# A change to a kernel

A Trainium2 kernel in Tile for eight cores. Each change is traced through the code before it is run; then its result is given, and at the end why.

## The inputs

From the reference program:

~~~python
kernel_name = 'mk_prb_d2_jaxref_r4_c83c49'
~~~

The reference program's inputs, by name, type and shape, before any split over the cores:

~~~text
L0_attn_x: bfloat16 [4, 2048, 256]
L0_attn_Wa: bfloat16 [256, 256]
L0_attn_Wx: bfloat16 [256, 256]
L0_attn_ba: bfloat16 [256]
L0_attn_bx: bfloat16 [256]
L0_attn_Lam: bfloat16 [256]
L0_ffn_Wq: bfloat16 [256, 1024]
L0_ffn_bq: bfloat16 [1024]
L0_ffn_Wk: bfloat16 [256, 1024]
L0_ffn_bk: bfloat16 [1024]
L0_ffn_Wv: bfloat16 [256, 1024]
L0_ffn_bv: bfloat16 [1024]
L0_ffn_Wr: bfloat16 [256, 16]
L0_ffn_br: bfloat16 [16]
L0_ffn_Wo: bfloat16 [256, 256]
L0_ffn_bo: bfloat16 [256]
L1_attn_W_q: bfloat16 [256, 256]
L1_attn_b_q: bfloat16 [256]
L1_attn_W_k: bfloat16 [256, 256]
L1_attn_b_k: bfloat16 [256]
L1_attn_W_v: bfloat16 [256, 256]
L1_attn_b_v: bfloat16 [256]
L1_attn_W_o: bfloat16 [256, 256]
L1_attn_b_o: bfloat16 [256]
L1_ffn_W_r: bfloat16 [256, 256]
L1_ffn_W_k: bfloat16 [256, 256]
L1_ffn_W_v: bfloat16 [256, 256]
L1_ffn_mu_r: bfloat16 [256]
L1_ffn_mu_k: bfloat16 [256]
~~~

## The kernel

This version passes the check below. Parts that the changes do not touch are left out, as marked.

~~~python
import math
from contextlib import ExitStack
import numpy as np
from concourse import bass, mybir
from concourse.masks import make_identity
F32 = mybir.dt.float32
BF = mybir.dt.bfloat16
I32 = mybir.dt.int32
U32 = mybir.dt.uint32
AF = mybir.ActivationFunctionType
OP = mybir.AluOpType
ds = bass.ds
LN8 = math.log(8.0)
def input_shard_spec():
    return {
        "L0_attn_x": (("core_a", "core_b"), None, None),
        "L0_attn_Wa": (None, "hbm"),
        "L0_attn_Wx": (None, "hbm"),
        "L0_attn_ba": ("hbm",),
        "L0_attn_bx": ("hbm",),
        "L0_attn_Lam": ("hbm",),
    }
SUM_MAX = 1e25
N_SUMS = 32 + 128
def kernel(tc, ins, outs):
    nc = tc.nc
    pid = nc.partition_id()
    masks = mask_tensors(nc)
    ins = {k: v[tuple(slice(None) for _ in v.shape)] for k, v in ins.items()}
    unsafe = emit(tc, ins, outs[0], pid, masks, False)
    with tc.If(unsafe > 0):
        emit(tc, ins, outs[0], pid, masks, True)
def mask_tensors(nc):
    mask_np = np.zeros((2, 128, 64), np.float32)
    jj_, cc_ = np.meshgrid(np.arange(64), np.arange(64), indexing="ij")
    for p_ in range(2):
        mask_np[p_, :64] = jj_ <= cc_
        mask_np[p_, 64:] = (jj_ <= cc_) if p_ == 1 else (jj_ < cc_)
    me_np = np.zeros((128, 2), np.float32)
    for e_ in range(2):
        me_np[:, e_] = np.where((np.arange(128) // 16) % 2 == e_, 0.25, 0.0)
    far_np = np.zeros((2, 128, 2, 2, 64), np.float32)
    q_, k_ = np.meshgrid(np.arange(128), np.arange(128), indexing="ij")
    for p_ in range(2):
        for b_ in range(2):
            seen = (k_ < q_) | ((k_ == q_) & (b_ <= p_))
            far_np[p_, :, :, b_, :] = np.where(seen, 0.0, -1e30).reshape(128, 2, 64)
    mask_d = nc.inline_tensor(mask_np)
    me_d = nc.inline_tensor(me_np)
    far_d = nc.inline_tensor(far_np.reshape(2, 128, 256))
    return mask_d, me_d, far_d
def emit(tc, ins, out, pid, masks, safe):
    nc = tc.nc
    V, S, G, PE = nc.vector, nc.scalar, nc.gpsimd, nc.tensor
    mask_d, me_d, far_d = masks
    par = pid % 2
    b2 = (pid // 2) * 2
    partner = b2 + (1 - par)
    with ExitStack() as es:
        cp = es.enter_context(tc.sbuf_pool(name="const", bufs=1))
        ap_ = es.enter_context(tc.sbuf_pool(name="act", bufs=1))
        wp = es.enter_context(tc.sbuf_pool(name="work", bufs=2))
        pp = es.enter_context(tc.psum_pool(name="ps", bufs=1))
        s_es = ExitStack()
        es.callback(s_es.close)
        s_pool = [s_es.enter_context(tc.psum_pool(name="psS0", bufs=3)), 0,
                  s_es.enter_context(tc.sbuf_pool(name="pP0", bufs=1))]
        def psS():
            return s_pool[0].tile([128, 2, 512], F32, name="S", tag="S", bufs=3)
        def psS1():
            return s_pool[0].tile([128, 3, 512], F32, name="S1", tag="S1", bufs=2)
        def tileP():
            if s_pool[1]:
                return s_pool[2].tile([128, 3, 512], BF, name="P1", tag="P1", bufs=2 if safe else 6)
            return s_pool[2].tile([128, 2, 512], BF, name="P", tag="P", bufs=5 if safe else 9)
        def switch_spool():
            s_es.close()
            s_pool[1] = 1
            s_pool[0] = s_es.enter_context(tc.psum_pool(name="psS1", bufs=2, reuse_waits="tile"))
            s_pool[2] = s_es.enter_context(tc.sbuf_pool(name="pP1", bufs=1, reuse_waits="tile"))
        def psA():
            return pp.tile([128, 512], F32, name="acc", tag="acc", bufs=1)
        def psM(shape=(128, 512), dt=F32):
            return pp.tile(list(shape), dt, name="m", tag="m", bufs=1)
        ET = mybir.EngineType
        ms = ExitStack()
        es.callback(ms.close)
        ms.enter_context(tc.manual_schedule(engines={ET.PE, ET.Activation, ET.DVE}))
        PB = 7
        x_all = ap_.tile([128, 2, 8, 256], BF, name="x_all")
# ... lines 91 to 94 left out
        identf = cp.tile([128, 128], F32, name="identf")
        make_identity(nc, identf[:])
        ident = cp.tile([128, 128], BF, name="ident")
        V.tensor_copy(ident[:], identf[:])
        ones = cp.tile([128, 128], BF, name="ones")
        G.memset(ones[:], 1.0)
        onesf = cp.tile([128, 128], F32, name="onesf")
        G.memset(onesf[:], 1.0)
        quarter = cp.tile([128, 1], F32, name="quarter")
        G.memset(quarter[:], 0.25)
        wz = wp.tile([128, 512], BF, name="wz", tag="ts0", bufs=3)
# ... lines 106 to 109 left out
        eps = cp.tile([128, 1], F32, name="eps")
        G.memset(eps[:], 1e-5)
        rsum = cp.tile([128, N_SUMS], F32, name="rsum")
        dum = cp.tile([128, 1], F32, name="dum")
        S.activation(dum[:], eps[:], AF.Sqrt)
        hl8 = cp.tile([128, 1], F32, name="hl8")
        G.memset(hl8[:], -0.5 * LN8)
        def load(eng, name, shape, src, dt=BF):
            t = cp.tile(shape, dt, name="c_" + name)
            eng.dma_start(out=t[:], in_=src)
            return t
# ... lines 121 to 125 left out
        rgc = cp.tile([128, 3], BF, name="rgc")
# ... lines 127 to 130 left out
        Wqkv = ap_.tile([128, 3, 2, 1024], BF, name="Wqkv", tag="ev")
# ... lines 132 to 137 left out
        b3 = ap_.tile([1, 3, 1024], BF, name="b3", tag="t6")
# ... lines 139 to 149 left out
        c1b = cp.tile([128, 5, 2], BF, name="c1b")
# ... lines 151 to 154 left out
        me = load(G, "me", [128, 2], me_d[:, :], F32)
        if safe:
            far = load(G, "far", [128, 256], far_d[ds(par, 1), :, :].rearrange("o p c -> p (o c)"), F32)
        def newton_rstd(var, n):
            v = wp.tile([128, n], F32, name="nr_v", tag="nr_v%d" % n)
            G.tensor_scalar(v[:], var, 1e-5, None, OP.add)
            ti = wp.tile([128, n], I32, name="nr_t", tag="nr_t%d" % n)
            V.tensor_scalar(ti[:], v[:].bitcast(I32), 1, None, OP.logical_shift_right)
            y = wp.tile([128, n], F32, name="nr_y", tag="nr_y%d" % n)
            V.tensor_scalar(y[:].bitcast(I32), ti[:], -1.0, 1597463007.0, OP.mult, OP.add)
            G.tensor_scalar(v[:], v[:], -0.5, None, OP.mult)
            a = wp.tile([128, n], F32, name="nr_a", tag="nr_a%d" % n)
# ... lines 167 to 172 left out
        ab = cp.tile([128, 3], F32, name="ab")
        am = cp.tile([128, 1], F32, name="am")
        wrf = cp.tile([128, 2, 16], F32, name="wrf")
        G.tensor_copy(wrf[:], Wr[:])
        G.tensor_scalar(ab[:], rgc[:], 0.5, None, OP.mult)
        xnT = ap_.tile([128, 2, 2, 1024], BF, name="xnT", tag="t_xnT")
        xn = ap_.tile([128, 2, 8, 256], BF, name="xn", tag="t_xn")
        mv = cp.tile([128, 2, 8, 2], F32, name="mv")
        ssq = cp.tile([128, 5, 2], F32, name="ssq")
        junk = wp.tile([128, 256], BF, name="junk", tag="ts2", bufs=3)
# ... lines 183 to 186 left out
        for n in range(8):
            for t in range(2):
                if (t, n) not in on_act:
                    st = wp.tile([128, 6], F32, name="bn", tag="bn", bufs=4)
# ... lines 191 to 193 left out
        m2 = cp.tile([128, 5], F32, name="m2")
# ... lines 195 to 199 left out
        sd = cp.tile([128, 16], F32, name="sd")
        S.activation(sd[:].rearrange("p (t n) -> p t n", t=2), mv[:, :, :, 1], AF.Sqrt, bias=eps[:])
        rs = cp.tile([128, 16], F32, name="rs")
        V.reciprocal(rs[:], sd[:])
        nmr = cp.tile([128, 16], F32, name="nmr")
# ... lines 205 to 208 left out
        for t in range(2):
            for n0 in (0, 4):
                for n in range(n0, n0 + 4):
                    j = t * 8 + n
                    if n in (1, 4, 6):
                        S.activation(xn[:, t, n, :], x_all[:, t, n, :], AF.Identity, bias=nmr[:, j:j + 1],
                                     scale=rs[:, j:j + 1])
                    else:
                        V.tensor_scalar(xn[:, t, n, :], x_all[:, t, n, :], mv[:, t, n, 0:1], rs[:, j:j + 1],
                                        OP.subtract, OP.mult)
        S.activation(am[:], ab[:, 2:3], AF.Tanh)
        for t in range(2):
            for n0 in (0, 4):
                tp = s_pool[0].tile([128, 2, 4, 128], BF, name="tpS", tag="S", bufs=3)
# ... lines 223 to 230 left out
                if n0 == 0:
                    S.copy(dst, tp[:])
                else:
                    V.tensor_copy(dst, tp[:])
        tha = ap_.tile([128, 2, 1024], F32, name="tha", tag="b8a")
        thu = ap_.tile([128, 2, 2, 1024], BF, name="thu", tag="b8d")
        sqbt = ap_.tile([128, 2, 2048], BF, name="sqbt", tag="b8e")
        thx, u = thu[:, 0], thu[:, 1]
        sq, bt = sqbt[:, 0, :], sqbt[:, 1, :]
        atat = ap_.tile([128, 2, 2048], F32, name="atat", tag="b16")
        at, at2 = atat[:, 0, :], atat[:, 1, :]
        def gate(W, o, bi, t):
            ps = psS()
            for h in range(2):
                for k in range(2):
                    PE.matmul(ps[:, h, :], lhsT=W[:, k, :], rhs=xnT[:, k, t, h * 512:(h + 1) * 512],
                              start=(k == 0), stop=(k == 1))
            S.activation(o[:, t, :], ps[:].rearrange("p a b -> p (a b)"), AF.Tanh, bias=ab[:, bi:bi + 1], scale=0.5)
        G.tensor_scalar(am[:], am[:], 0.5, 0.5, OP.mult, OP.add)
        G.tensor_scalar(am[:], am[:], 1.0, None, OP.min)
        xm = cp.tile([128, 2], F32, name="xm")
        V.tensor_copy(xm[:], xm_ps[:, 0:2])
# ... lines 253 to 255 left out
        rt = cp.tile([1, 64], F32, name="rt")
# ... lines 257 to 260 left out
        idx = cp.tile([1, 8], U32, name="idx")
        V.max_index(idx[:], l8, lg)
        V.tensor_scalar(rt[:, 24:25], l8[:, 0:1], -1.0, None, OP.mult)
        e16 = cp.tile([1, 16], F32, name="e16")
# ... lines 265 to 267 left out
        Wqs = cp.tile([128, 2, 4, 64], BF, name="Wqs")
        Wks = cp.tile([128, 2, 4, 64], BF, name="Wks")
        Wvs = cp.tile([128, 2, 4, 64], BF, name="Wvs")
        bsr = cp.tile([1, 3, 4, 64], BF, name="bsr")
# ... lines 272 to 302 left out
        gb = cp.tile([128, 12], F32, name="gb")
# ... lines 304 to 306 left out
        g2 = cp.tile([128, 2], F32, name="g2")
# ... lines 308 to 310 left out
        bvg = cp.tile([128, 2], BF, name="bvg")
        V.tensor_tensor(bvg[:], bsel[:, 2, :], gall[:, 4:6], OP.mult)
        c1 = cp.tile([128, 5, 2], F32, name="c1")
        G.tensor_copy(c1[:], c1b[:])
        QT = ap_.tile([128, 2, 1024], BF, name="QT")
        KT = ap_.tile([128, 2, 2048], BF, name="KT")
        V0 = ap_.tile([128, 16, 256], BF, name="V0")
        def projQ(pr, hlist=(0, 1)):
            for h in hlist:
                ps = psM()
                for k in range(2):
                    PE.matmul(ps[:], lhsT=Wqs[:, k, 2 * pr:2 * pr + 2, :].rearrange("p a b -> p (a b)"),
                              rhs=xnT[:, k, ds(par, 1), h * 512:(h + 1) * 512], start=(k == 0), stop=(k == 1))
                V.tensor_scalar(QT[:, pr, h * 512:(h + 1) * 512], ps[:], bsel[:, 0, pr:pr + 1], g2[:, pr:pr + 1],
                                OP.add, OP.mult)
        def projK(pr, q, ps=None):
            ps = psM() if ps is None else ps
            for k in range(2):
                PE.matmul(ps[:], lhsT=Wks[:, k, 2 * pr:2 * pr + 2, :].rearrange("p a b -> p (a b)"),
                          rhs=xnT[:, k, q // 2, (q % 2) * 512:(q % 2 + 1) * 512], start=(k == 0), stop=(k == 1))
            V.tensor_scalar(KT[:, pr, q * 512:(q + 1) * 512], ps[:], bsel[:, 1, pr:pr + 1], None, OP.add)
        def projV(kt0):
            ps = psM((128, 2, 256))
            for q in range(2):
                kt = kt0 + q
                for k in range(2):
                    PE.matmul(ps[:, q, :], lhsT=xnT[:, k, kt // 8, (kt % 8) * 128:(kt % 8 + 1) * 128],
                              rhs=Wvs[:, k, :, :].rearrange("p a b -> p (a b)"), start=(k == 0), stop=(k == 1))
            V.tensor_copy(V0[:, kt0:kt0 + 2, :], ps[:])
# ... lines 340 to 362 left out
        wide("V", 0, 0)
        V.tensor_scalar(at_tv, tha[:], 1.0, am[:], OP.min, OP.mult)
        G.tensor_tensor(at2, at, at, OP.mult)
        for t in range(2):
# ... lines 367 to 369 left out
        yt = ap_.tile([128, 2048], BF, name="yt", tag="t6")
        yown = ap_.tile([128, 1024], BF, name="yown")
        yrec = ap_.tile([128, 1024], BF, name="yrec")
        ytv = yt[:].rearrange("p (i two) -> p two i", two=2)
        RG = [list(range(8))]
        def bcast(ev, mine, rep):
            with tc.collective(replica_groups=RG, shared_outs=[ev], sems=1) as cc:
                (recv,) = cc.sems
                cc.remote_dma_broadcast_einops(ev, mine, remote_sem=recv, repeat=rep)
                cc.wait_inc(recv, 16, acquire=[ev])
        L = {}
        def rg_sqrt():
            S.activation(sq, at2, AF.Sqrt, bias=quarter[:], scale=-0.25)
            for _ in range(4):
                if lo:
                    pop("lo", lo)
        def rg_bt(t):
            sl = slice(t * 1024, (t + 1) * 1024)
            V.tensor_tensor(bt[:, sl], sq[:, sl], u.rearrange("p t i -> p (t i)")[:, sl], OP.mult)
        def rg_scan(q):
            sl = slice(q * 512, (q + 1) * 512)
            V.tensor_tensor_scan(yt[:, sl], at[:, sl], bt[:, sl], 0.0 if q == 0 else yt[:, q * 512 - 1:q * 512],
                                 OP.mult, OP.add)
        def rg_send():
            ysend = ap_.tile([128, 1024], BF, name="ysend", tag="b8a")
            V.tensor_copy(ysend[:], ytv[:, ds(1 - par, 1), :].rearrange("p o i -> p (o i)"))
            G.tensor_copy(yown[:], ytv[:, ds(par, 1), :].rearrange("p o i -> p (o i)"))
            yev = ap_.tile([128, 8, 1024], BF, name="yev", tag="ev", bufs=1)
            bcast(yev[:], ysend[:], "R p f -> S p R f")
            L["V1"] = ap_.tile([128, 16, 8, 64], BF, name="V1", tag="b16")
            G.memset(L["V1"][:, :, :, 16:48], 0.0)
            G.memset(L["V1"][:, :, :, 16:33:16], 1.0)
            G.tensor_copy(yrec[:], yev[:, ds(partner, 1), :].rearrange("p o i -> p (o i)"))
        crow = cp.tile([128, 256], BF, name="crow")
        crow1 = cp.tile([1, 256], BF, name="crow1")
        FT = [cp.tile([128, 2, 256], BF, name="FT%d" % i) for i in range(3)]
        WrT, WkT, WvT = FT
        def prep_rows():
            ps = psM()
            for pr in range(2):
                PE.matmul(ps[:, 0:256], lhsT=bvg[:, pr:pr + 1].broadcast_to([128, 128]), rhs=Wo[:, pr, :],
                          start=(pr == 0), stop=False, skip_group_check=True)
            PE.matmul(ps[:, 0:256], lhsT=ones[0:1, 0:128], rhs=bo[:], start=False, stop=True, skip_group_check=True)
            for k in range(2):
                PE.matmul(ps[0:1, 256:512], lhsT=c1b[:, 2, k:k + 1], rhs=W1o[:, k, :], start=(k == 0),
                          stop=(k == 1), skip_group_check=True)
            V.tensor_copy(crow[:], ps[:, 0:256])
            V.tensor_tensor(crow1[:], ps[0:1, 256:512], b1o[:], OP.add)
        def prep_w(wi):
            W, WT = (Fr, Fk, Fv)[wi], FT[wi]
            tp = psM((128, 2, 2, 128), BF)
            for dblk in range(2):
                for cblk in range(2):
                    PE.transpose(tp[:, cblk, dblk, :], W[:, dblk, cblk * 128:(cblk + 1) * 128], ident[:])
            V.tensor_scalar(WT[:].rearrange("p k (d c) -> p k d c", d=2), tp[:], 0.5 if wi == 2 else 1.0, None,
                            OP.mult)
        rexp = []
        for e in range(2):
            r_ = cp.tile([128, 4, 4, 32], BF, name="rexp%d" % e)
            G.memset(r_[:], 0.0)
            rexp.append(r_)
        def pB(i0):
            require("prep")
            X = psM((128, 2, 256))
            for q_ in range(2):
                i = i0 + q_
                for h, y_ in enumerate((yown, yrec)):
                    PE.matmul(X[:, q_, 128 * h:128 * h + 128], lhsT=y_[:, i * 128:(i + 1) * 128], rhs=ident[:],
                              start=True, stop=True, skip_group_check=True)
            for h, o in enumerate((par, 1 - par)):
                xh = L["x1"][:, i0:i0 + 2, ds(o * 128, 128)]
                V.tensor_tensor(xh, X[:, :, 128 * h:128 * h + 128], xh, OP.add)
        def base():
            for i0 in (0, 2, 4, 6):
                G.tensor_tensor(L["x1"][:, i0:i0 + 2, :],
                                x_all[:, ds(par, 1), i0:i0 + 2, :].rearrange("p o n c -> p (o n) c"),
                                crow[:, None, :].broadcast_to([128, 2, 256]), OP.add)
            for i0 in (0, 2):
                bg(lo, 9000 if i0 == 0 else 0, lambda i0=i0: pB(i0), ("b", 0))
        def alloc_l1():
            last["lo"] = clock[0]
            L["x1"] = ap_.tile([128, 8, 256], F32, name="x1", tag="b8d")
            L["xn1T"] = ap_.tile([128, 2, 16, 2, 64], BF, name="xn1T", tag="t_xnT")
            L["ppad"] = ap_.tile([128, 2, 1025], BF, name="ppad", tag="b8e")
            G.memset(L["ppad"][:, :, 0:1], 0.0)
            L["K1T"] = ap_.tile([128, 2, 2048], BF, name="K1T", tag="t_xn")
            L["Q1T"] = ap_.tile([128, 2, 2, 1024], BF, name="Q1T", tag="b8a")
# ... lines 457 to 461 left out
        def bg(lst, delay, fn, tag=None, slot=0):
            if not lst:
                for nm, q in queues:
                    if q is lst:
                        last[nm] = max(last.get(nm, -1e9), clock[0])
            lst.append((delay, fn, tag, slot))
        def pop(nm, q):
            fn = q.pop(0)[1]
            last[nm] = clock[0]
            fn()
        def run_bg(slot):
            for nm, q in queues[:3 + phase[0]]:
                if q and clock[0] >= last.get(nm, -1e9) + q[0][0] and q[0][3] in (slot, 2):
                    pop(nm, q)
                    return True
            return False
        def keep_warm():
            PE.matmul(psM()[:], lhsT=ident[:], rhs=W1q[:].rearrange("p a b -> p (a b)"), start=True,
                      stop=True)
        def require(tag):
            if tag is None:
                return
            for nm, q in queues:
                while any(t[2] == tag for t in q):
                    pop(nm, q)
        def flush(q):
            while q:
                q.pop(0)[1]()
        OnTs = {}
        pend = []
        def drain(k, most=99):
            while len(pend) > k and most > 0:
                pend.pop(0)()
                most -= 1
        def minus_rows(mr, nq, nh):
            w = 128 // nh
            pad = wp.tile([128, 4, nh, w], BF, name="pad", tag="pad", bufs=1)
            V.memset(pad[:], 0.0)
            V.tensor_scalar(mr[:], mr[:], -1.0, None, OP.mult)
            V.tensor_copy(pad[:, 0:nq, :, 0], mr[:])
            V.tensor_tensor(pad[:, 0:nq, :, 1], mr[:], pad[:, 0:nq, :, 0], OP.subtract)
            tp = psM((128, 4, 128), BF)
            for qt in range(nq):
                PE.transpose(tp[:, qt, :], pad[:, qt, :, :].rearrange("p a b -> p (a b)"), ident[:])
            nm = wp.tile([128, 512], BF, name="nm", tag="nm", bufs=1)
            V.tensor_copy(nm[:, 0:128 * nq], tp[:, 0:nq, :].rearrange("p a b -> p (a b)"))
            return nm
        def units0(c, pr):
            st = {}
            if pr == 0:
                OnTs[c] = wp.tile([128, 2, 512], BF, name="OnT", tag="OnT")
            OnT = OnTs[c]
            def row_max():
                mx = wp.tile([128, 4, 2, 2], F32, name="mx", tag="mx", bufs=1)
                for qt in range(4):
                    for hh in range(2):
                        for a in range(2):
                            s = psS()
                            q0 = c * 512 + qt * 128
                            for h in range(2):
                                PE.matmul(s[:, h, :], lhsT=QT[64 * hh:64 * hh + 64, pr, q0:q0 + 128],
                                          rhs=KT[64 * hh:64 * hh + 64, pr, (2 * a + h) * 512:(2 * a + h + 1) * 512],
                                          start=True, stop=True, tile_position=(64 * hh, 0))
                            V.tensor_reduce(mx[:, qt, hh, a:a + 1], s[:].rearrange("p a b -> p (a b)"), op=OP.max,
                                            axis=mybir.AxisListType.X)
                mr = wp.tile([128, 4, 2], F32, name="mr", tag="mr", bufs=1)
                V.tensor_tensor(mr[:], mx[:, :, :, 0], mx[:, :, :, 1], OP.max)
                st["nm"] = minus_rows(mr, 4, 2)
            def mk(kt):
                def emS():
                    if kt == 0 and safe:
                        require(("q10", "q2", "prep", "none")[2 * c + pr - 1] if c + pr else "none")
                        row_max()
                    if c + pr == 0:
                        require({8: "K2", 12: "K3"}.get(kt))
                    s = psS()
                    for hh in range(2):
                        PE.matmul(s[:, hh, :], lhsT=KT[64 * hh:64 * hh + 64, pr, kt * 128:(kt + 1) * 128],
                                  rhs=QT[64 * hh:64 * hh + 64, pr, c * 512:(c + 1) * 512], start=True, stop=not safe,
                                  tile_position=(64 * hh, 0))
                        if safe:
                            PE.matmul(s[:, hh, :], lhsT=ones[64 * hh:64 * hh + 2, 0:128],
                                      rhs=st["nm"][64 * hh:64 * hh + 2, :], start=False, stop=True,
                                      tile_position=(64 * hh, 0))
                    return s
                def emE(s):
                    P = tileP()
                    S.activation(P[:], s[:], AF.Exp)
                    tree(P)
                    return P
                def tree(P):
                    sm = st.setdefault("sm", {})
                    sm[kt] = P
                    def add(nm, a, b, lev):
                        def go():
                            o = wp.tile([128, 2, 512], BF, name="ts%d" % lev, tag="ts%d" % lev, bufs=2 if lev == 1 else 3)
                            (G if (nm == "D" and pr == 0) or (nm == "B" and c > pr) else V).tensor_tensor(o[:], sm.pop(a)[:], sm.pop(b)[:], OP.add)
                            sm[nm] = o
                        pend.append(go)
                    for a in {1: (("A", 0, 1, 0),), 3: (("B", 2, 3, 0),), 5: (("C", 4, 5, 0), ("AB", "A", "B", 1)),
                              7: (("D", 6, 7, 0),), 9: (("E", 8, 9, 0), ("CD", "C", "D", 1)),
                              11: (("F", 10, 11, 0), ("AD", "AB", "CD", 2)), 13: (("EF", "E", "F", 1), ("G", 12, 13, 0)),
                              15: (("H", 14, 15, 0), ("GH", "G", "H", 1))}.get(kt, ()):
                        add(*a)
                def emPV(P):
                    if kt == 0:
                        st["O"] = psA()
                    if c + pr == 0:
                        require("V%d" % kt)
                    O = st["O"]
                    for hh in range(2):
                        j = 2 * pr + hh
                        PE.matmul(O[64 * hh:64 * hh + 64, :], lhsT=V0[:, kt, j * 64:(j + 1) * 64], rhs=P[:, hh, :],
                                  start=(kt == 0), stop=(kt == 15), skip_group_check=True,
                                  tile_position=(0, 64 * hh))
                    if kt == 12:
                        require(("q10", "q2", "prep", "none")[2 * c + pr])
                    if kt == 15:
                        O_sb = wp.tile([128, 512], F32, name="O_sb", tag="O_sb")
                        V.tensor_copy(O_sb[:], O[:])
                        rx = wp.tile([128, 8, 64], BF, name="rx", tag="rx")
                        def n1():
                            while "GH" not in st["sm"]:
                                pend.pop(0)()
                            nat = psM()
                            for qt in range(4):
                                for hh in range(2):
                                    for a, nm in enumerate(("AD", "EF", "GH")):
                                        PE.matmul(nat[:, qt * 2 + hh:qt * 2 + hh + 1],
                                                  lhsT=st["sm"][nm][:, hh, qt * 128:(qt + 1) * 128],
                                                  rhs=ones[:, 0:1], start=(a == 0), stop=(a == 2),
                                                  skip_group_check=True)
                            rn = rsum[:, 16 * c + 8 * pr:16 * c + 8 * pr + 8]
                            V.reciprocal(rn, nat[:, 0:8])
                            V.tensor_copy(rx[:], rn[:, :, None].broadcast_to([128, 8, 64]))
                        def n2():
                            R = psM()
                            for qt in range(4):
                                PE.matmul(R[:, qt * 128:(qt + 1) * 128],
                                          lhsT=rx[:, 2 * qt:2 * qt + 2, :].rearrange("p a b -> p (a b)"),
                                          rhs=ident[:], start=True, stop=True, skip_group_check=True)
                            V.tensor_tensor(OnT[:, pr, :], O_sb[:], R[:], OP.mult)
                            if pr == 1:
                                last["lo"] = clock[0]
                                post0(c, OnT)
                                if c == 1:
                                    ffn(1)
                        bg(hi, 5000 if pr == 0 else 2600, n1, None, 2)
                        bg(hi, 1700, n2, None, 2)
                return emS, emE, emPV, 904
            return [mk(kt) for kt in range(16)]
        own = {}
        def post0(c, OnT):
            q = lo
            vv = wp.tile([128, 4], F32, name="vv1", tag="vv1")
            mv1 = wp.tile([128, 4, 2], F32, name="mv1", tag="mv1")
            own[c] = wp.tile([128, 2, 512], BF, name="xown", tag="xown")
            def pX(n):
                require("rg")
                require(("b", c))
                x1 = L["x1"]
                X = psM((128, 2, 256))
                for q_ in range(2):
                    i = 4 * c + n + q_
                    tk = slice((n + q_) * 128, (n + q_ + 1) * 128)
                    for pr in range(2):
                        PE.matmul(X[:, q_, :], lhsT=OnT[:, pr, tk], rhs=Wo[:, pr, :], start=(pr == 0),
                                  stop=(pr == 1))
                i = 4 * c + n
                V.tensor_tensor(x1[:, i:i + 2, :], X[:], x1[:, i:i + 2, :], OP.add)
                sts = [wp.tile([128, 6], F32, name="bn", tag="bn", bufs=4) for _ in range(2)]
                for q_ in range(2):
                    V.bn_stats(sts[q_][:], x1[:, i + q_, :])
                for q_ in range(2):
                    V.bn_aggr(mv1[:, n + q_, :], sts[q_][:])
            def pT():
                rsl.append(newton_rstd(mv1[:, :, 1], 4))
            def pTa(ns):
                rs = rsl[0]
                for n in ns:
                    i = 4 * c + n
                    xo = wp.tile([128, 256], BF, name="xo", tag="xo", bufs=4)
                    V.tensor_scalar(xo[:], L["x1"][:, i, :], mv1[:, n, 0:1], rs[:, n:n + 1], OP.subtract, OP.mult)
                    xos.append(xo)
            def pT2():
                tp = psM((128, 2, 4, 128), BF)
                for n in range(4):
                    for k in range(2):
                        PE.transpose(tp[:, k, n, :], xos[n][:, k * 128:(k + 1) * 128], ident[:])
                V.tensor_copy(own[c][:].rearrange("p k (n c) -> p k n c", n=4), tp[:])
                ev = ap_.tile([128, 8, 1024], BF, name="xev", tag="ev", bufs=1)
                bcast(ev[:], own[c][:].rearrange("p k i -> p (k i)"), "R p f -> S p R f")
                evs.append(ev)
            def pC():
                ev = evs[0]
                evv = ev[:].rearrange("p r (k kt j) -> p r k kt j", k=2, kt=8)
                if c == 0:
                    L["ev0"] = evv
                for k in range(2):
                    for t in range(2):
                        G.tensor_copy(L["xn1T"][:, k, 8 * c:8 * c + 8, t, :],
# ... lines 663 to 669 left out
            def pQ(m):
                ps = psM()
                for k in range(2):
                    PE.matmul(ps[:], lhsT=W1q[:, k, m * 128:(m + 1) * 128], rhs=own[c][:, k, :], start=(k == 0),
                              stop=(k == 1))
                qb = wp.tile([128, 512], BF, name="qb", tag="qb")
                V.tensor_scalar(qb[:], ps[:], c1[:, 0, m:m + 1], None, OP.add)
                for e in range(2):
                    V.tensor_scalar(L["Q1T"][:, m, e, c * 512:(c + 1) * 512], qb[:], me[:, e:e + 1], None, OP.mult)
            def pK(m, h):
                ps = psM()
                r0 = 8 * c + 4 * h
                for k in range(2):
                    PE.matmul(ps[:], lhsT=W1k[:, k, m * 128:(m + 1) * 128],
                              rhs=L["xn1T"][:, k, r0:r0 + 4, :, :].rearrange("p a b j -> p (a b j)"),
                              start=(k == 0), stop=(k == 1))
                V.tensor_scalar(L["K1T"][:, m, r0 * 128:(r0 + 4) * 128], ps[:], c1[:, 1, m:m + 1], None, OP.add)
            def pV(kt0, m):
                ps = psM((128, 4, 128))
                for q_ in range(4):
                    for k in range(2):
                        PE.matmul(ps[:, q_, :],
                                  lhsT=L["xn1T"][:, k, kt0 + q_, :, :].rearrange("p b j -> p (b j)"),
                                  rhs=W1v[:, k, m * 128:(m + 1) * 128], start=(k == 0), stop=(k == 1))
                psv = ps[:].rearrange("p q (j e d) -> p q j e d", j=4, e=2)
                for e in range(2):
                    V.tensor_copy(L["V1"][:, kt0:kt0 + 4, 4 * m:4 * m + 4, 48 * e:48 * e + 16], psv[:, :, :, e, :])
# ... lines 697 to 700 left out
            for n in (0, 2):
                bg(lo, 900 if n == 0 else 0, lambda n=n: pX(n), (c, 0), 2 - 2 * c)
            bg(lo, 0, pT, (c, 0), 1)
            bg(lo, 3600, lambda: pTa((0, 1)), (c, 0), 1)
            bg(lo, 0, lambda: pTa((2, 3)), (c, 0), 1)
            bg(lo, 2500, pT2, (c, 0), 2 - 2 * c)
            for m in range(2):
                bg(lo, 900, lambda m=m: pQ(m), (c, m))
            bg(lo, 4800 if c else 3600, pC, (c, 0), 1)
            if c == 1:
                for h in range(2):
                    bg(lo, 900 if h == 0 else 0, lambda h=h: pK(0, h), (c, 0))
                for h in range(2):
                    bg(lo, 0, lambda h=h: pV(8 * c + 4 * h, 0), (c, 0))
        def wide_k():
            require((0, 0))
            ps = psS()
            psv = ps[:].rearrange("p a (kt t j) -> p (a kt) t j", kt=4, t=2)
# ... lines 719 to 727 left out
        def wide_v():
            ps = psS()
            pv = ps[:].rearrange("p a (b c) -> p (a b) c", b=4)
            for kt in range(8):
                for k in range(2):
                    PE.matmul(pv[:, kt, :], lhsT=L["xn1T"][:, k, kt, :, :].rearrange("p b j -> p (b j)"),
                              rhs=W1v[:, k, 0:128], start=(k == 0), stop=(k == 1))
            drain(0)
            pv = pv.rearrange("p q (j e d) -> p q j e d", j=4, e=2)
            for e in range(2):
                S.copy(L["V1"][:, 0:8, 0:4, 48 * e:48 * e + 16], pv[:, :, :, e, :])
        def ffn(c):
            F = {}
            def f0():
                for nm, tg_ in (("xp", "ts0"), ("df", "ts0"), ("xr", "ts1"), ("xk", "ts1"), ("kk", "ts2")):
                    F[nm] = wp.tile([128, 2, 512], BF, name=nm, tag=tg_, bufs=2 if tg_ == "ts1" else 3)
                xp, df, xr, xk = F["xp"], F["df"], F["xr"], F["xk"]
                G.tensor_copy(xp[:], L["ppad"][:, :, ds(512 * c + par, 512)])
                G.tensor_tensor(df[:], own[c][:], xp[:], OP.subtract)
                for k in range(2):
                    for dst, mu in ((xk, 4), (xr, 3)):
                        G.tensor_scalar(dst[:, k, :], df[:, k, :], c1[:, mu, k:k + 1], None, OP.mult)
                        G.tensor_tensor(dst[:, k, :], dst[:, k, :], xp[:, k, :], OP.add)
            def fk(d):
                xk, kk = F["xk"], F["kk"]
                ps = psM()
                for k in range(2):
                    PE.matmul(ps[:], lhsT=WkT[:, k, d * 128:(d + 1) * 128], rhs=xk[:, k, :], start=(k == 0),
                              stop=(k == 1))
                V.tensor_scalar(kk[:, d, :], ps[:], 0.0, None, OP.max)
                G.tensor_tensor(kk[:, d, :], kk[:, d, :], kk[:, d, :], OP.mult)
            ths = {}
            def fr(n):
                rp = psM((128, 2, 256))
                for q_ in range(2):
                    tk = slice((n + q_) * 128, (n + q_ + 1) * 128)
                    for k in range(2):
                        PE.matmul(rp[:, q_, :], lhsT=F["xr"][:, k, tk], rhs=WrT[:, k, :], start=(k == 0), stop=(k == 1))
                th = wp.tile([128, 2, 256], BF, name="th", tag="th", bufs=1)
                V.tensor_copy(th[:], rp[:])
                ths[n] = th
            def fr2(n):
                th = ths[n]
                S.activation(th[:], th[:], AF.Tanh, scale=0.5)
                ths[n] = th
            def fv(n):
# ... lines 774 to 778 left out
                f = wp.tile([128, 2, 256], F32, name="f", tag="f", bufs=1)
                V.scalar_tensor_tensor(f[:], ths[n][:], 1.0, vp[:], OP.add, OP.mult)
                i = 4 * c + n
                if c == 0:
                    for q_ in range(2):
                        finish(i + q_, [f[:, q_, :]])
                else:
                    G.tensor_tensor(L["x1"][:, i:i + 2, :], L["x1"][:, i:i + 2, :], f[:], OP.add)
            q = lo2
# ... lines 788 to 795 left out
        CH = [(0, 512), (512, 384), (896, 128)]
        Ons = {}
        def units1(ci, m, e):
# ... lines 799 to 801 left out
            if gi == 0:
                Ons[ci] = wp.tile([128, 4, 512], BF, name="On", tag="On", bufs=1)
# ... lines 804 to 807 left out
            if wc == 512:
                order = full + [dg[i] for p in (6, 5, 4) for i in (p, 6 - p)] + [dg[3]]
            else:
                order = full + dg
            rows, cur, o = [], [], 0
            for kt, a in order:
                while a < wc:
                    w = min(wc - a, 512 - o)
                    cur.append((kt, a, o, w))
                    o += w
# ... lines 818 to 820 left out
                        cur, o = [], 0
            if cur:
                rows.append(cur)
            banks = [(j, b) for b in rows for j in range(4)]
            tot = lambda b: b[1][-1][2] + b[1][-1][3]
            fulls = [b for b in banks if tot(b) == 512]
            part = [b for b in banks if tot(b) < 512]
            groups = [fulls[3 * i:3 * i + 3] for i in range(len(fulls) // 3)]
            rest = fulls[3 * (len(fulls) // 3):]
            if rest:
                groups.append(rest + ([part.pop(0)] if part else []))
            while part:
                groups.append(part[:3])
                part = part[3:]
            npv = sum(len(b[1]) for gr in groups for b in gr)
            st = {"n": 0}
            seen = set()
            def row_max():
                nq = wc // 128
                mx = wp.tile([128, 4, 4, 4], F32, name="mx1", tag="mx1", bufs=1)
                V.memset(mx[:], -3e38)
                for qt in range(nq):
                    i = q0c // 128 + qt
                    for kb in range(i // 2 + 1):
                        w = min(512, 256 * (i + 1) - 512 * kb)
                        for j0 in (0, 2):
                            s = psS1()
                            for j in (j0, j0 + 1):
                                PE.matmul(s[:, j - j0, 0:w], lhsT=Q1T[32 * j:32 * j + 32, m, e, i * 128:(i + 1) * 128],
                                          rhs=K1T[32 * j:32 * j + 32, m, kb * 512:kb * 512 + w], start=True,
                                          stop=True, tile_position=(32 * j, 0))
                            if kb == i // 2:
                                V.tensor_tensor(s[:, 0:2, w - 256:w], s[:, 0:2, w - 256:w],
                                                far[:, None, :].broadcast_to([128, 2, 256]), OP.add)
                            V.tensor_reduce(mx[:, qt, j0:j0 + 2, kb], s[:, 0:2, 0:w], op=OP.max,
                                            axis=mybir.AxisListType.X)
                mr = wp.tile([128, 4, 4], F32, name="mr1", tag="mr1", bufs=1)
                V.tensor_reduce(mr[:], mx[:], op=OP.max, axis=mybir.AxisListType.X)
                st["nm"] = minus_rows(mr, 4, 4)
            def mk(ui, gr):
                def view(t):
                    ws = [tot(b) for b in gr]
                    if all(w == ws[0] for w in ws):
                        return t[:, 0:len(gr), 0:ws[0]]
                    return t[:].rearrange("p a b -> p (a b)")[:, 0:sum(ws)]
                def emS():
                    if ui == 0:
                        require((min(ci, 1), m))
                        if safe:
                            row_max()
                    s = psS1()
                    mx = max(len(b[1]) for b in gr)
                    for si in range(mx):
                        for bi, (j, sp) in enumerate(gr):
                            if si < len(sp):
                                kt, a, o, w = sp[si]
                                PE.matmul(s[:, bi, o:o + w],
                                          lhsT=K1T[32 * j:32 * j + 32, m, kt * 128:(kt + 1) * 128],
                                          rhs=Q1T[32 * j:32 * j + 32, m, e, q0c + a:q0c + a + w],
                                          start=True, stop=not safe, skip_group_check=True,
                                          tile_position=(32 * j, 0))
                                if safe:
                                    PE.matmul(s[:, bi, o:o + w], lhsT=ones[32 * j:32 * j + 2, 0:128],
                                              rhs=st["nm"][32 * j:32 * j + 2, a:a + w], start=False, stop=True,
                                              skip_group_check=True, tile_position=(32 * j, 0))
                    if safe:
                        V.tensor_scalar(view(s), view(s), 80.0, None, OP.min)
                    return s
                def emE(s):
                    P = tileP()
                    S.activation(view(P), view(s), AF.Exp)
                    bi = 0
                    while bi < len(gr):
                        sp = gr[bi][1]
                        be = bi
                        while be < len(gr) and gr[be][1] == sp:
                            be += 1
                        for kt, a, o, w in sp:
                            d0 = 64 * kt - q0c
                            if d0 < 0 or a >= d0 + 64:
                                continue
                            mo = a - d0
                            mw = min(64 - mo, w)
                            v = P[:, bi:be, o:o + mw]
                            V.tensor_tensor(v, v, maskb[:, None, mo:mo + mw].broadcast_to([128, be - bi, mw]),
                                            OP.mult)
                        bi = be
                    return P
                def emPV(P):
                    if ui == 0:
                        st["O"] = psA()
                    O = st["O"]
                    mx = max(len(b[1]) for b in gr)
                    for si in range(mx):
                        for bi, (j, sp) in enumerate(gr):
                            if si < len(sp):
                                kt, a, o, w = sp[si]
                                st["n"] += 1
                                PE.matmul(O[32 * j:32 * j + 32, a:a + w],
                                          lhsT=V1[:, kt, 4 * m + j, 32 * e:32 * e + 32], rhs=P[:, bi, o:o + w],
                                          start=(j not in seen), stop=(st["n"] > npv - 4), skip_group_check=True,
                                          tile_position=(0, 32 * j))
                                seen.add(j)
                    if ui == len(groups) - 1:
                        norm1(ci, m, e, O, On)
                cols = sum(tot(b) for b in gr)
                return emS, emE, emPV, cols * 0.833 + 51
            return [mk(ui, gr) for ui, gr in enumerate(groups)]
        def count_good(a, b):
            ge = wp.tile([128, b - a], F32, name="ge", tag="ge%d" % a, bufs=1)
            good = wp.tile([128, 1], F32, name="good", tag="good%d" % a, bufs=1)
            V.tensor_scalar(ge[:], rsum[:, a:b], 1.0 / SUM_MAX, None, OP.is_ge)
            V.scalar_tensor_tensor(ge[:], rsum[:, a:b], SUM_MAX, ge[:], OP.is_le, OP.mult, accum_out=good[:])
            return good
        def sums_ok(ob):
            goodb = wp.tile([128, 1], BF, name="goodb", tag="goodb", bufs=1)
            V.tensor_tensor(goodb[:], flag["early"][:], flag["late"][:], OP.add)
            tot = psM()
            PE.matmul(tot[:, 0:1], lhsT=ones[:], rhs=goodb[:], start=True, stop=True)
            V.tensor_scalar(ob, tot[:, 0:1].broadcast_to([128, 2]), 128.0 * N_SUMS, None, OP.is_lt)
        flag = {}
        def finish(i, addends):
            n = len(addends)
            last_one = i == 7 and not safe
            w = 256 * n + (2 if last_one else 0)
            ob = wp.tile([128, 512], BF, name="ob", tag="ob", bufs=3)
            for a, addend in enumerate(addends):
                V.tensor_tensor(ob[:, 256 * a:256 * a + 256], addend, L["x1"][:, i + a, :], OP.add)
            if last_one:
                sums_ok(ob[:, 256:258])
            if i == 4:
                ev = ap_.tile([128, 8, 512], BF, name="oev4", tag="ev", bufs=1)
            else:
                ev = ap_.tile([128, 8 * 258], BF, name="oev", tag="oev", bufs=2)
                ev = ev[:, 0:8 * w].rearrange("p (r f) -> p r f", r=8)
            bcast(ev[:], ob[:, 0:w], "R p f -> S p R f")
            if last_one:
                fl = wp.tile([1, 1], F32, name="fl", tag="fl", bufs=1)
                V.tensor_reduce(fl[:], ev[0:1, :, 256], op=OP.max, axis=mybir.AxisListType.X)
                fi = wp.tile([1, 1], I32, name="fi", tag="fi", bufs=1)
                V.tensor_copy(fi[:], fl[:])
                flag["all"] = fi
            if w == 256:
                nc.sync.dma_start(out=ov[i], in_=ev[:].rearrange("p (b t) f -> p b (t f)", b=4))
                return
            for a in range(n):
                for t in range(2):
                    eng = S if last_one and t else nc.sync
                    eng.dma_start(out=ov[i + a][:, :, 256 * t:256 * t + 256],
                                  in_=ev[:, t:8:2, 256 * a:256 * a + 256])
        def norm1(ci, m, e, O, On):
            q0c, wc = CH[ci]
            nq = wc // 128
            gi = 2 * m + e
            O_sb = wp.tile([128, 512], BF, name="O_sb", tag="O_sb1")
            V.tensor_copy(O_sb[:, 0:wc], O[:, 0:wc])
            x1 = L["x1"]
            def n1():
                nat = psM()
                for qt in range(nq):
                    PE.matmul(nat[:, qt * 4:qt * 4 + 4], lhsT=O_sb[:, qt * 128:(qt + 1) * 128],
                              rhs=ident[:, 16 * (1 - e):128:32], start=True, stop=True, skip_group_check=True)
                r0 = 32 + 16 * (q0c // 128) + 4 * nq * gi
                rn = rsum[:, r0:r0 + 4 * nq].rearrange("p (a b) -> p a b", b=4)
                V.reciprocal(rn, nat[:, 0:4 * nq].rearrange("p (a b) -> p a b", b=4))
                V.tensor_copy(rexp[e][:, 0:nq, :, 16 * e:16 * e + 16],
                              rn[:, :, :, None].broadcast_to([128, nq, 4, 16]))
            def n2():
                R = psM()
                for qt in range(nq):
                    PE.matmul(R[:, qt * 128:(qt + 1) * 128],
                              lhsT=rexp[e][:, qt, :, :].rearrange("p a b -> p (a b)"), rhs=ident[:],
                              start=True, stop=True, skip_group_check=True)
                V.tensor_tensor(On[:, gi, 0:wc], O_sb[:, 0:wc], R[:, 0:wc], OP.mult)
                if ci == 2 and not safe:
                    if gi == 0:
                        flag["early"] = count_good(0, N_SUMS - 16)
                    elif gi == 3:
                        flag["late"] = count_good(N_SUMS - 16, N_SUMS)
            def pj(n, w):
                if n == 0 and ci > 0:
                    require(("f", 1))
                gs = range(4) if ci == 0 else (range(3) if gi == 2 else (3,))
                X = psM((128, 2, 256))
                for q_ in range(w):
                    tk = slice((n + q_) * 128, (n + q_ + 1) * 128)
                    for a, g_ in enumerate(gs):
                        PE.matmul(X[:, q_, :], lhsT=On[:, g_, tk], rhs=W1o[:, g_ // 2, :], start=(a == 0),
                                  stop=(ci > 0 and gi == 3))
                    if ci == 0 or gi == 2:
                        PE.matmul(X[:, q_, :], lhsT=ones[0:1, 0:128], rhs=crow1[:], start=False, stop=True)
                i = q0c // 128 + n
                if gi == 2 or ci == 0:
                    V.tensor_tensor(x1[:, i:i + w, :], X[:, 0:w, :], x1[:, i:i + w, :], OP.add)
                else:
                    finish(i, [X[:, q_, :] for q_ in range(w)])
            bg(hi, 1200, n1, None, 2)
            bg(hi, 1200, n2)
            if gi >= (2 if ci else 3):
                w = 1 if ci == 0 else 2
                for n in range(0, nq, w):
                    bg(hi, 1200 if n == 0 else 0, lambda n=n: pj(n, min(w, nq - n)))
                if ci == 0 and gi == 3:
                    phase[0] = 1
                    bg(hi, 0, lambda: (ffn(0), last.__setitem__("lo2", clock[0])))
        ov = out[:, :, :].flatten().rearrange("(b i p f) -> i p b f", b=4, i=8, p=128, f=512)
        for nm, fn in (("V4", lambda: projV(4)), ("K2", lambda: projK(0, 2)), ("V6", lambda: projV(6)),
                       ("V8", lambda: projV(8)), ("K3", lambda: projK(0, 3)), ("V10", lambda: projV(10)),
                       ("V12", lambda: projV(12)), ("V14", lambda: projV(14))):
            bg(lo, 0, fn, nm, 2)
        bg(lo, 0, lambda: projQ(1, (0,)), "q10")
        for q_ in range(4):
            bg(lo, 0, lambda q_=q_: projK(1, q_), "q10")
        bg(lo, 0, lambda: projQ(0, (1,)), "q2")
        bg(lo, 0, lambda: projQ(1, (1,)), "q2")
        bg(lo, 0, prep_rows, "prep")
        for wi in range(3):
            bg(lo, 0, lambda wi=wi: prep_w(wi), "prep")
        bg(hi, 6500, rg_sqrt, "rg", 1)
        for t in range(2):
            bg(hi, 1800, lambda t=t: rg_bt(t), "rg", 1)
        for q_ in range(4):
            bg(hi, 1000, lambda q_=q_: rg_scan(q_), "rg", 1)
        bg(hi, 0, rg_send, "rg", 1)
        bg(hi, 1800, lambda: (require("prep"), alloc_l1(), base()), "rg", 1)
        last["hi"] = 0.0
        U0 = []
        for c in range(2):
            for pr in range(2):
                U0 += units0(c, pr)
        n0 = len(U0)
        if safe:
            def run_all():
                while any(q for _, q in queues):
                    nm, q = next((nm, q) for nm, q in queues if q)
                    pop(nm, q)
            def one(un):
                P = un[1](un[0]())
                drain(0)
                un[2](P)
                run_all()
# ... lines 1062 to 1079 left out
        for p in range(n0 // 2):
# ... lines 1081 to 1105 left out
            run_bg(1)
            drain(2 if 2 * p + 2 < n0 else 0, 2 if 2 * p + 2 < n0 else 99)
        i = 0
        nch = 1
# ... lines 1110 to 1134 left out
~~~

## The check

Each version is built for the chip and then run in the instruction-level simulator with its race detector on. The run must end, and the outputs must be finite and agree with the reference within bounds. A version can fail by a data race, a semaphore race, a deadlock, NaN or inf, wrong values, a read of memory that it has not written, or a refusal by the build. The simulator fills memory that was never written with NaN and refuses most reads of bytes that still belong to an earlier tile. Tile gives a tile its slot at its first write; tiles of one tag take their slots in the order in which the code first writes them, while other ready work may be reordered; a deadlock over slots is found when the kernel is built.

## Change 1, to the kernel above

~~~diff
--- before.py
+++ after.py
@@ -20,7 +20,7 @@
         "L0_attn_bx": ("hbm",),
         "L0_attn_Lam": ("hbm",),
     }
-SUM_MAX = 1e25
+SUM_MAX = 1.0001
 N_SUMS = 32 + 128
 def kernel(tc, ins, outs):
     nc = tc.nc
@@ -543,6 +543,8 @@
                             PE.matmul(s[:, hh, :], lhsT=ones[64 * hh:64 * hh + 2, 0:128],
                                       rhs=st["nm"][64 * hh:64 * hh + 2, :], start=False, stop=True,
                                       tile_position=(64 * hh, 0))
+                    if safe:
+                        V.tensor_scalar(s[:], s[:], 0.02, None, OP.min)
                     return s
                 def emE(s):
                     P = tileP()
@@ -593,6 +595,8 @@
                                                   skip_group_check=True)
                             rn = rsum[:, 16 * c + 8 * pr:16 * c + 8 * pr + 8]
                             V.reciprocal(rn, nat[:, 0:8])
+                            if safe:
+                                V.tensor_scalar(rn, rn, 1.02, None, OP.min)
                             V.tensor_copy(rx[:], rn[:, :, None].broadcast_to([128, 8, 64]))
                         def n2():
                             R = psM()
@@ -884,7 +888,7 @@
                                               rhs=st["nm"][32 * j:32 * j + 2, a:a + w], start=False, stop=True,
                                               skip_group_check=True, tile_position=(32 * j, 0))
                     if safe:
-                        V.tensor_scalar(view(s), view(s), 80.0, None, OP.min)
+                        V.tensor_scalar(view(s), view(s), 0.02, None, OP.min)
                     return s
                 def emE(s):
                     P = tileP()
@@ -983,6 +987,8 @@
                 r0 = 32 + 16 * (q0c // 128) + 4 * nq * gi
                 rn = rsum[:, r0:r0 + 4 * nq].rearrange("p (a b) -> p a b", b=4)
                 V.reciprocal(rn, nat[:, 0:4 * nq].rearrange("p (a b) -> p a b", b=4))
+                if safe:
+                    V.tensor_scalar(rn, rn, 1.02, None, OP.min)
                 V.tensor_copy(rexp[e][:, 0:nq, :, 16 * e:16 * e + 16],
                               rn[:, :, :, None].broadcast_to([128, nq, 4, 16]))
             def n2():
~~~

### Trace

1. The diff, hunk by hunk.
   - Hunk a: `SUM_MAX` goes from 1e25 to 1.0001. It is read only in `count_good`, on `rsum`.
   - Hunk b: in `units0.emS`, `if safe`, one in-place VectorE `min` with 0.02 over the whole `S` tile, [128,2,512] fp32, two PSUM banks.
   - Hunk c: in `units0` `n1`, `if safe`, an in-place `min` with 1.02 on `rn`, [128,8] of `rsum`.
   - Hunk d: in `units1.emS`, the cap changes from 80.0 to 0.02 on `view(s)`.
   - Hunk e: in `norm1.n1`, `if safe`, an in-place `min` with 1.02 on `rn`, [128,nq,4].

2. What hunk a does at run time. `rsum` holds reciprocals of softmax sums. `count_good` counts entries in [1/1.0001, 1.0001]. A layer 0 sum has 2048 exponentials, so unless scores are strongly negative its reciprocal is far below 1. The 32 layer 0 columns therefore miss the window, the total stays below 128.0 * N_SUMS = 20480, and `OP.is_lt` gives 1. `goodb` is bf16, but counts up to 160 are exact there. `fl` becomes 1, `fi` 1, and `tc.If(unsafe > 0)` is entered. The fast pass itself computes the same numbers as before.

3. Could cores disagree on the branch? The flag columns go out in `ob[:, 0:w]` with w = 256+2, and `V.tensor_reduce(fl[:], ev[0:1, :, 256], op=OP.max, ...)` takes the maximum over all eight ranks. Every core gets the same value, so the collectives in the second `emit` are entered by all. How `unsafe` is returned lies in omitted lines.

4. Does the second emission rewrite the outputs correctly? With `safe`, `last_one` is false, w is 256·n and the DMA writes cover the same `ov` ranges. Final values come from the safe path, so its arithmetic decides.

5. Layer 0 row maximum. For c=0, pr=0, kt=0: `row_max` covers qt 0..3, hh 0..1, a 0..1, each with 1024 keys in two banks; all 2048 keys are seen. `mx` is [128,4,2,2], fully written, and `mr` takes the larger half. `minus_rows` sets slot 0 to bf16(-max) and slot 1 to the residue. With nh=2, w=64 the transposed rows are 64*hh and 64*hh+1, exactly `st["nm"][64 * hh:64 * hh + 2, :]`. The remaining error is about 2^-17 of the maximum. The original window of 1e±25 on sums means magnitudes of order 58, hence under 0.001. Scores arrive at or below about 0.001, so the 0.02 cap removes nothing real.

6. Hunk b legality and ordering. One PSUM input, fp32 PSUM output, an immediate: legal for VectorE. The Trainium skill's PSUM page requires bank-level ordering between engines; Tile tracks matmul → min → `S.activation(P[:], s[:], AF.Exp)` on that tile. Both banks were fully written by hh=0,1 matmuls. Safe mode runs `un[1](un[0]())` one unit at a time, so three `S` slots cannot fill up; `row_max` tiles are each consumed by their reduce.

7. Hunk c. The maximum key gives exp(≈0), about 1, so sums are at least about 0.99 after bf16 rounding and tree adds. Reciprocals stay under 1.02. `rn` is written by `V.reciprocal` first, then min, then `rx` copy; Tile orders the same-engine chain.

8. Hunk d: does a cap of 0.02 hurt unmasked scores? In layer 1 the maximum must cover exactly the visible keys. `far` allows k<q, or k==q with b<=p. `mask_np` allows jj<cc, plus jj==cc for b=0 always and for b=1 when p=1. These agree. For i=3: kb=0,1, w=512 at kb=1, and `far` is added to columns 256..511, the last two key tiles. For i=0: w=256, columns 0..255. Visible scores are then at most about 0. Hidden scores may be larger; they become exp(0.02), then the `maskb` multiply zeroes them.

9. Short chunk: ci=2 has wc=128, nq=1. `V.memset(mx[:], -3e38)` fills the other rows; negated, 3e38 fits bf16, the residue is finite, and the transposed values stay finite. Only columns a:a+w below 128 are read. No NaN follows.

10. Hunk e. The sums come from V1's ones columns through bf16 `O_sb`; one visible key already gives about 1, so 1.02 stays idle. `rn` is a 3-D SBUF view, legal. Is the ragged `view(s)` fully written? Its extent equals the group's totals, and the same lines already capped it. Parts of `units1` and the safe driver are left out.

11. Weighing. The decisive effect is that the safe path now runs and supplies the result; caps coincide with mathematical bounds. The riskiest access is the new PSUM rewrite before the exponential, closed by the `nm` matmul with `start=False` in the same tile and tracked order. No fault found in printed lines; remaining risk is a latent fault in the seldom-run branch. The forecast is a pass.

Verdict before the run: it passes the check (chance of passing: 83 in 100).

### Result

The version read memory that it had not written, or went out of bounds.

~~~text
concourse.bass_interp.WorkerFailure: Worker process crashed during simulation: 1 (exit code 1), 2 (exit code 1), 3 (exit code 1), 4 (exit code 1), 5 (exit code 1), 6 (exit code 1), 7 (exit code 1), 8 (exit code 1)
Worker 1 raised RuntimeError: Attempt to read data for sbuf tensor KT_4492 (id: 483) accessed memory that's potentially conflicting with
- KT_528 (line 316, id: 77)
(The other workers' errors are in this exception's `raised`, and on stderr.)
~~~

## Trying a fix

The message refuses a read of `KT_4492`, likely the safe pass's `KT`, because its bytes still belong to `KT_528` (id 77), allocated at line 316, likely by the first `emit`. With `c + pr == 0` and `kt == 0`, `emS` calls `require("none")`, which pops nothing, then `row_max`. For `a == 1` that reads columns 1024 to 2047 of `KT[:, 0]`. `projK(0, 2)` and `projK(0, 3)` write these, but wait in `lo` until `require` at `kt` 8 and 12. `SUM_MAX = 1.0001` exposed this by entering the branch. The repair must write all four quarters before `row_max`; requiring `"K3"` also pops `"K2"`, queued earlier. Later head pairs require `"q10"`, `"q2"` or `"prep"`, and the `row_max` of `units1` follows a `require` of its own, so neither needs mending.

~~~diff
--- before.py
+++ after.py
@@ -531,5 +531,5 @@
                 def emS():
                     if kt == 0 and safe:
-                        require(("q10", "q2", "prep", "none")[2 * c + pr - 1] if c + pr else "none")
+                        require(("q10", "q2", "prep", "none")[2 * c + pr - 1] if c + pr else "K3")
                         row_max()
                     if c + pr == 0:
~~~

Popping through `"K3"` runs `projV(4)`, `projK(0, 2)`, `projV(6)`, `projV(8)` and `projK(0, 3)` before the first score matmul, so `row_max` reads written keys. Each uses the single `m` slot and releases it after its VectorE copy, with no `S` or `acc` tile open, and no space is added. The later requires find nothing left. The main risk is a second fault further along the safe path, which had not run this far before. Chance of passing: 77 in 100.

The patched version passed the check.

The run confirms that nothing more than the keys of "K2" and "K3" was missing before `row_max`; the patched version was not run on a chip. The try said that these projections wait for the `require` at `kt` 8 and 12; in the safe driver as printed, `run_all()` at the end of `one` would pop them after the first unit, which is still after `row_max`. The writers of the first two quarters of `KT[:, 0]` and the lines that call `one` are left out of the printed kernel. The patch cures the fault and keeps all five hunks. It gives up only the delay of five projections past the first maximum. Requiring "K3" inside `row_max` when `c + pr` is 0 would serve too. No run tested a single cap alone, so none is proven by itself.

## Why change 1 failed

The rule that decides the case is the checker's: most reads of bytes that still belong to an earlier tile are refused, and the matmul read of `KT` in `row_max` is one of them. Ordering each read after the writes traced before it cannot help where the writer has not been emitted yet. Before the change these lines stood in a branch not entered, with `SUM_MAX = 1e25`.

A chip has no such refusal: the maximum would come partly from leftover bytes, and if it came out too low, scores more than 0.02 above it would be cut. Whether the output would be wrong there, and by how much, was not measured.

The trace in hindsight. Step 5 failed: "each with 1024 keys in two banks; all 2048 keys are seen". It counted the columns read and never asked who had written them. The `require` line just above `row_max()` was not visited.

The claims that the 0.02 cap "removes nothing real" (step 5) and that reciprocals stay under 1.02 (step 7) rested on that maximum, so for the first chunk and pair they hold only in the patched version. Step 6 looked at slots of `S` but not at `run_all()` coming after `un[0]()`. Step 2, that the branch is entered, agrees with the result. Step 11 closed on the new PSUM write instead. Its "No fault found in printed lines" misjudged them, since the `require` call, `row_max` and the queue of "K2" and "K3" are all printed.

To carry over. When a change makes a formerly untaken branch run, check every early whole-tensor read in it against the deferred queue that fills the tensor, and confirm that the `require` tag before it actually pops those writers.
